# RWKV block multiplied by an expert-choice mixture of experts, with residual

A Trainium2 kernel in Tile, and a series of changes to it. Each change is traced through the code, then its result is given.

A first loop over 16 batches normalizes each one and writes its router logits into `prob`. `route()` applies the softmax, finds each expert's threshold bit by bit over 30 bits, and writes `gate`. For each batch `recurrent` computes the time-mix and channel-mix parts, with scans on VectorE and projections on TensorE, and `experts` runs eight gated MLPs, multiplies their Silu by the recurrent result, adds `x` and stores. Tiles of one tag share a fixed number of slots: three for `act`, two each for `x`, `xnT` and `x0`, one for `hp`. Data dependences and the release of slots order the engines, and the eight PSUM banks are split 2, 3, 2 and 1 over four pools.

## The inputs

The reference program's inputs, by name, type and shape:

~~~text
L0_attn_x: float32 [16, 512, 256]
L0_attn_ln0_w: float32 [256]
L0_attn_ln0_b: float32 [256]
L0_attn_ln1_w: float32 [256]
L0_attn_ln1_b: float32 [256]
L0_attn_ln2_w: float32 [256]
L0_attn_ln2_b: float32 [256]
L0_attn_time_decay: float32 [256]
L0_attn_time_first: float32 [256]
L0_attn_tmk: float32 [256]
L0_attn_tmv: float32 [256]
L0_attn_tmr: float32 [256]
L0_attn_Wk: float32 [256, 256]
L0_attn_Wv: float32 [256, 256]
L0_attn_Wr: float32 [256, 256]
L0_attn_Wo: float32 [256, 256]
L0_attn_cmk: float32 [256]
L0_attn_cmr: float32 [256]
L0_attn_Wfk: float32 [1024, 256]
L0_attn_Wfr: float32 [256, 256]
L0_attn_Wfv: float32 [256, 1024]
L0_ffn_Wg: float32 [256, 8]
L0_ffn_W1: float32 [8, 256, 512]
L0_ffn_W2: float32 [8, 512, 256]
~~~

## The kernel

This version passes the check below.

~~~python
from contextlib import ExitStack
import concourse.bass as bass
import concourse.tile as tile
from concourse import mybir
from concourse.masks import make_identity
from concourse._compat import with_exitstack
F32 = mybir.dt.float32
I32 = mybir.dt.int32
AF = mybir.ActivationFunctionType
ALU = mybir.AluOpType
AX = mybir.AxisListType
PSUM = bass.MemoryType.PSUM
EPS = 1e-5
P = 128
VECS = ["ln1_w", "ln1_b", "ln2_w", "ln2_b", "time_decay", "time_first", "tmk", "tmv", "tmr", "cmk", "cmr"]
@with_exitstack
def rwkv_times_moe_kernel(ctx: ExitStack, tc: tile.TileContext, a, out: bass.AP):
    nc = tc.nc
    x = a["x"]
    B, T, C = x.shape
    E = a["Wg"].shape[1]
    F = a["W1"].shape[2]
    H = a["WfkT"].shape[1]
    NJ = T // P
    NC = C // P
    NF = F // P
    NH = H // P
    NT = B * NJ
    CAP = max(1, B * T // E)
    assert B * E == P and NC == 2 and NF == 4 and NH == 8 and T == 512
    const = ctx.enter_context(tc.tile_pool(name="const", bufs=1))
    work = ctx.enter_context(tc.tile_pool(name="work", bufs=1))
    pp_tr = ctx.enter_context(tc.tile_pool(name="pp_tr", bufs=2, space=PSUM))
    pp_mm = ctx.enter_context(tc.tile_pool(name="pp_mm", bufs=3, space=PSUM))
    pp_ot = ctx.enter_context(tc.tile_pool(name="pp_ot", bufs=2, space=PSUM))
    pp_sm = ctx.enter_context(tc.tile_pool(name="pp_sm", bufs=1, space=PSUM))
    ident = const.tile([P, P], F32, name="ident")
    make_identity(nc, ident)
    eps_t = const.tile([P, 1], F32, name="eps_t")
    nc.vector.memset(eps_t, EPS)
    lag = const.tile([P, P], I32, name="lag")
    nc.gpsimd.iota(lag, [[1, P]], base=0, channel_multiplier=-1)
    same = const.tile([P, P], F32, name="same")
    before = const.tile([P, P], F32, name="before")
    lagm = const.tile([P, P], I32, name="lagm")
    nc.vector.tensor_single_scalar(lagm, lag, E - 1, ALU.bitwise_and)
    nc.vector.tensor_scalar(same, lagm, 0.0, None, ALU.is_equal)
    nc.vector.tensor_scalar(before, lag, 0.0, None, ALU.is_gt)
    nc.vector.tensor_tensor(before, before, same, ALU.mult)
    order = const.tile([P, E], F32, name="order")
    for e in range(E):
        nc.vector.memset(order[:, e : e + 1], float(E - e))
    wg = const.tile([P, NC, E], F32, name="wg")
    nc.sync.dma_start(wg, a["Wg"].rearrange("(c p) e -> p c e", p=P))
    NV = len(VECS)
    rows = const.tile([NV * NC, P], F32, name="rows")
    for i, n in enumerate(VECS):
        nc.scalar.dma_start(rows[i * NC : (i + 1) * NC, :], a[n].rearrange("(c p) -> c p", p=P))
    ln0w = const.tile([P, C], F32, name="ln0w")
    ln0b = const.tile([P, C], F32, name="ln0b")
    nc.scalar.dma_start(ln0w, a["ln0_w"].partition_broadcast(P))
    nc.scalar.dma_start(ln0b, a["ln0_b"].partition_broadcast(P))
    cols = const.tile([P, NV * NC], F32, name="cols")
    ps_c = pp_sm.tile([P, NV * NC], F32, tag="sm", name="ps_c")
    nc.tensor.transpose(ps_c, rows, ident[: NV * NC, : NV * NC])
    nc.vector.tensor_copy(cols, ps_c)
    rest = const.tile([P, NV * NC], F32, name="rest")
    nc.vector.tensor_scalar(rest, cols, -1.0, 1.0, ALU.mult, ALU.add)
    i_td = VECS.index("time_decay") * NC
    wcol = const.tile([P, NC], F32, name="wcol")
    nc.scalar.activation(wcol, cols[:, i_td : i_td + NC], AF.Exp)
    nc.vector.tensor_scalar(wcol, wcol, -1.0, None, ALU.mult)
    def col(name, h, of=cols):
        i = VECS.index(name) * NC + h
        return of[:, i : i + 1]
    def weight(name, n_in, n_out):
        t = const.tile([P, n_in, n_out], F32, name=f"{name}_sb")
        nc.gpsimd.dma_start(t, a[name].rearrange("(c p) o -> p c o", p=P))
        return t
    wk = weight("WkT", NC, C)
    wv = weight("WvT", NC, C)
    wr = weight("WrT", NC, C)
    wo = weight("WoT", NC, C)
    wfk = weight("WfkT", NC, H)
    wfr = weight("WfrT", NC, C)
    wfv = weight("WfvT", NH, C)
    w1 = const.tile([P, E, NC, F], F32, name="w1_sb")
    w2 = const.tile([P, E, NF, C], F32, name="w2_sb")
    for e in range(E):
        nc.gpsimd.dma_start(w1[:, e], a["W1"][e].rearrange("(c p) f -> p c f", p=P))
        nc.gpsimd.dma_start(w2[:, e], a["W2"][e].rearrange("(c p) d -> p c d", p=P))
    mv_all = const.tile([P, NT, 2], F32, name="mv_all")
    rs_all = const.tile([P, NT], F32, name="rs_all")
    prob = const.tile([P, NT, E], F32, name="prob")
    gate = const.tile([P, NT, E], F32, name="gate")
    def load_x(b, name):
        t = work.tile([P, NJ, C], F32, tag="x", bufs=2, name=f"{name}{b}")
        nc.sync.dma_start(t, x[b].rearrange("(j p) c -> p j c", p=P))
        return t
    def ln_stats(src, mv, rs, name):
        st = work.tile([P, NJ, 6], F32, tag="st", bufs=2, name=f"st_{name}")
        for j in range(NJ):
            nc.vector.bn_stats(st[:, j, :], src[:, j, :])
        for j in range(NJ):
            nc.vector.bn_aggr(mv[:, j, :], st[:, j, :])
        sd = work.tile([P, NJ], F32, tag="sd", bufs=2, name=f"sd_{name}")
        nc.scalar.activation(sd, mv[:, :, 1], AF.Sqrt, bias=eps_t)
        nc.vector.reciprocal(rs, sd)
    def normalize(dst, src, mv, rs):
        for j in range(NJ):
            nc.vector.tensor_scalar(
                dst[:, j, :], src[:, j, :], mv[:, j, 0:1], rs[:, j : j + 1], ALU.subtract, ALU.mult
            )
    def transposed(src, h, name):
        ps = pp_tr.tile([P, T], F32, tag="tr", name=f"{name}_{h}")
        for j in range(NJ):
            nc.tensor.transpose(ps[:, j * P : (j + 1) * P], src[:, j, h * P : (h + 1) * P], ident)
        return ps
    def normalized_x(b, xt, name):
        g = slice(b * NJ, (b + 1) * NJ)
        xn = work.tile([P, NJ, C], F32, tag="tok", bufs=2, name=f"xn_{name}{b}")
        normalize(xn, xt, mv_all[:, g, :], rs_all[:, g])
        xnT = work.tile([P, NC, T], F32, tag="xnT", bufs=2, name=f"xnT_{name}{b}")
        for h in range(NC):
            ps = transposed(xn, h, f"xnps_{name}{b}")
            nc.any.tensor_copy(xnT[:, h, :], ps)
        return xn, xnT
    for b in range(B):
        g = slice(b * NJ, (b + 1) * NJ)
        xt = load_x(b, "xa")
        ln_stats(xt, mv_all[:, g, :], rs_all[:, g], f"a{b}")
        _, xnT = normalized_x(b, xt, "a")
        lg = pp_sm.tile([P, NJ, E], F32, tag="sm", name=f"lg{b}")
        for j in range(NJ):
            for h in range(NC):
                nc.tensor.matmul(
                    lg[:, j, :], lhsT=xnT[:, h, j * P : (j + 1) * P], rhs=wg[:, h, :],
                    start=(h == 0), stop=(h == NC - 1),
                )
        nc.vector.tensor_copy(prob.rearrange("p (j b) e -> p j b e", b=B)[:, :, b, :], lg)
    def over_e(t):
        return t[:, :, None].to_broadcast([P, NT, E])
    def route():
        buf = work.tile([P, 4, T], F32, tag="act", bufs=3, name="route_buf")
        red = work.tile([P, NT], F32, tag="red", name="red")
        nc.vector.tensor_reduce(red, prob, AX.X, ALU.max)
        nc.vector.tensor_tensor(prob, prob, over_e(red), ALU.subtract)
        nc.scalar.activation(prob, prob, AF.Exp)
        nc.vector.tensor_reduce(red, prob, AX.X, ALU.add)
        nc.vector.reciprocal(red, red)
        nc.vector.tensor_tensor(prob, prob, over_e(red), ALU.mult)
        pe = buf[:, 0, :]
        ps = pp_tr.tile([P, T], F32, tag="tr", name="ps_pe")
        for j in range(NJ):
            nc.tensor.transpose(ps[:, j * P : (j + 1) * P], prob[:, j * B : (j + 1) * B, :], ident)
        nc.vector.tensor_copy(pe, ps)
        junk = buf[:, 1, :]
        thr = const.tile([P, 1], I32, name="thr")
        nc.vector.memset(thr, 0)
        for bit in range(29, -1, -1):
            cand = work.tile([P, 1], I32, tag="cand", bufs=2, name=f"cand{bit}")
            cnt = work.tile([P, 1], F32, tag="cnt", bufs=2, name=f"cnt{bit}")
            enough = work.tile([P, 1], I32, tag="enough", bufs=2, name=f"enough{bit}")
            nc.vector.tensor_single_scalar(cand, thr, 1 << bit, ALU.bitwise_or)
            nc.vector.tensor_scalar(junk, pe, cand.bitcast(F32), None, ALU.is_ge, ALU.add, accum_out=cnt)
            total = pp_sm.tile([P, 1], F32, tag="sm", name=f"total{bit}")
            nc.tensor.matmul(total, lhsT=same, rhs=cnt, start=True, stop=True)
            nc.vector.tensor_scalar(enough, total, float(CAP), None, ALU.is_ge)
            nc.vector.copy_predicated(thr, enough, cand)
        thr_f = thr.bitcast(F32)
        gt = buf[:, 1, :]
        eq = buf[:, 2, :]
        n_gt = work.tile([P, 1], F32, tag="n_gt", name="n_gt")
        n_eq = work.tile([P, 1], F32, tag="n_eq", name="n_eq")
        nc.vector.tensor_scalar(gt, pe, thr_f, None, ALU.is_gt, ALU.add, accum_out=n_gt)
        nc.vector.tensor_scalar(eq, pe, thr_f, None, ALU.is_equal, ALU.add, accum_out=n_eq)
        room = work.tile([P, 1], F32, tag="room", name="room")
        tot = pp_sm.tile([P, 1], F32, tag="sm", name="tot_gt")
        nc.tensor.matmul(tot, lhsT=same, rhs=n_gt, start=True, stop=True)
        nc.vector.tensor_scalar(room, tot, -1.0, float(CAP), ALU.mult, ALU.add)
        prior = work.tile([P, 1], F32, tag="prior", name="prior")
        tot2 = pp_sm.tile([P, 1], F32, tag="sm", name="tot_eq")
        nc.tensor.matmul(tot2, lhsT=before, rhs=n_eq, start=True, stop=True)
        nc.vector.tensor_copy(prior, tot2)
        rank = buf[:, 3, :]
        nc.vector.tensor_tensor_scan(rank, eq, eq, prior, ALU.add, ALU.max)
        nc.vector.scalar_tensor_tensor(eq, rank, room, eq, ALU.is_le, ALU.mult)
        nc.vector.tensor_tensor(gt, gt, eq, ALU.add)
        sel = buf[:, 2, :].rearrange("p (t e) -> p t e", e=E)
        ps2 = pp_tr.tile([P, T], F32, tag="tr", name="ps_sel")
        for j in range(NJ):
            nc.tensor.transpose(ps2[:, j * P : (j + 1) * P], gt[:, j * P : (j + 1) * P], ident)
        nc.vector.tensor_copy(buf[:, 2, :], ps2)
        anys = work.tile([P, NT], F32, tag="red", name="anys")
        nc.vector.tensor_reduce(anys, sel, AX.X, ALU.max)
        nc.vector.tensor_scalar(anys, anys, -1.0, 1.0, ALU.mult, ALU.add)
        nc.vector.tensor_tensor(sel, sel, over_e(anys), ALU.max)
        score = buf[:, 3, :].rearrange("p (t e) -> p t e", e=E)
        nc.vector.tensor_tensor(score, prob, sel, ALU.mult)
        nc.vector.scalar_tensor_tensor(score, sel, -1.0, score, ALU.add, ALU.add)
        best = work.tile([P, NT], F32, tag="best", name="best")
        nc.vector.tensor_reduce(best, score, AX.X, ALU.max)
        nc.vector.tensor_tensor(sel, score, over_e(best), ALU.is_equal)
        nc.vector.tensor_tensor(sel, sel, order[:, None, :].to_broadcast([P, NT, E]), ALU.mult)
        first = work.tile([P, NT], F32, tag="red", name="first")
        nc.vector.tensor_reduce(first, sel, AX.X, ALU.max)
        nc.vector.tensor_tensor(sel, sel, over_e(first), ALU.is_equal)
        nc.vector.tensor_tensor(gate, sel, over_e(best), ALU.mult)
    def f4(name):
        return work.tile([P, NC, T], F32, tag="f4", bufs=6, name=name)
    def shifted_norm(src, mv, rs, wname, bname, name):
        n = work.tile([P, NJ, C], F32, tag="tok", bufs=2, name=f"n_{name}")
        normalize(n, src, mv, rs)
        hp = work.tile([P, NC, T + 1], F32, tag="hp", bufs=1, name=f"hp_{name}")
        nc.gpsimd.memset(hp[:, :, 0:1], 0.0)
        for h in range(NC):
            ps = transposed(n, h, f"nps_{name}")
            nc.scalar.activation(hp[:, h, 1:], ps, AF.Identity, bias=col(bname, h), scale=col(wname, h))
        return hp
    def mix(hp, tm, name):
        m = f4(f"mix_{name}")
        for h in range(NC):
            nc.scalar.mul(m[:, h, :], hp[:, h, 0:T], col(tm, h, rest))
            nc.vector.scalar_tensor_tensor(
                m[:, h, :], hp[:, h, 1:], col(tm, h), m[:, h, :], ALU.mult, ALU.add
            )
        return m
    def project(w, src, o, name):
        ps = pp_mm.tile([P, T], F32, tag="mm", name=name)
        for h in range(NC):
            nc.tensor.matmul(
                ps, lhsT=w[:, h, o * P : (o + 1) * P], rhs=src[:, h, :], start=(h == 0), stop=(h == NC - 1)
            )
        return ps
    def wkv(kT, vT, h, name):
        k, v = kT[:, h, :], vT[:, h, :]
        w, u = wcol[:, h : h + 1], col("time_first", h)
        def seq(tag, first):
            t = work.tile([P, T + 1], F32, tag=tag, name=f"{tag}_{name}")
            nc.gpsimd.memset(t[:, 0:1], first)
            return t
        pp, aa, bb = seq("pp", -1e38), seq("aa", 0.0), seq("bb", 0.0)
        pp0, aa0, bb0 = pp[:, 0:T], aa[:, 0:T], bb[:, 0:T]
        nc.vector.tensor_tensor_scan(pp[:, 1:], w.to_broadcast([P, T]), k, -1e38, ALU.add, ALU.max)
        ee = work.tile([P, 2, T], F32, tag="ee", bufs=2, name=f"ee_{name}")
        nc.vector.scalar_tensor_tensor(ee[:, 0, :], pp0, w, pp[:, 1:], ALU.add, ALU.subtract)
        nc.vector.tensor_tensor(ee[:, 1, :], k, pp[:, 1:], ALU.subtract)
        nc.scalar.activation(ee, ee, AF.Exp)
        ff = work.tile([P, 2, T], F32, tag="ee", bufs=2, name=f"ff_{name}")
        nc.vector.scalar_tensor_tensor(ff[:, 1, :], k, u, pp0, ALU.add, ALU.max)
        nc.vector.tensor_tensor(ff[:, 0, :], pp0, ff[:, 1, :], ALU.subtract)
        nc.vector.scalar_tensor_tensor(ff[:, 1, :], k, u, ff[:, 1, :], ALU.add, ALU.subtract)
        nc.scalar.activation(ff, ff, AF.Exp)
        ev = pp0
        nc.gpsimd.tensor_tensor(ev, ee[:, 1, :], v, ALU.mult)
        nc.vector.tensor_tensor_scan(bb[:, 1:], ee[:, 0, :], ee[:, 1, :], 0.0, ALU.mult, ALU.add)
        nc.vector.tensor_tensor_scan(aa[:, 1:], ee[:, 0, :], ev, 0.0, ALU.mult, ALU.add)
        nc.gpsimd.tensor_tensor(v, ff[:, 1, :], v, ALU.mult)
        nc.vector.tensor_tensor(bb0, ff[:, 0, :], bb0, ALU.mult)
        nc.vector.tensor_tensor(bb0, bb0, ff[:, 1, :], ALU.add)
        nc.vector.tensor_tensor(aa0, ff[:, 0, :], aa0, ALU.mult)
        nc.vector.tensor_tensor(v, v, aa0, ALU.add)
        nc.vector.reciprocal(bb0, bb0)
        nc.vector.tensor_tensor(v, v, bb0, ALU.mult)
    def token_major(lhsT_of, w, n, j, ps, jj):
        for c in range(n):
            nc.tensor.matmul(
                ps[:, jj, :], lhsT=lhsT_of(c, j), rhs=w[:, c, :], start=(c == 0), stop=(c == n - 1)
            )
    def recurrent(b):
        xt = load_x(b, "xc")
        xn, xnT = normalized_x(b, xt, "c")
        mv = work.tile([P, 3, NJ, 2], F32, tag="mv", bufs=2, name=f"mv{b}")
        rs = work.tile([P, 3, NJ], F32, tag="rs", bufs=2, name=f"rs{b}")
        ln_stats(xn, mv[:, 0], rs[:, 0], f"c{b}_0")
        x0 = work.tile([P, NJ, C], F32, tag="x0", bufs=2, name=f"x0_{b}")
        normalize(x0, xn, mv[:, 0], rs[:, 0])
        nc.gpsimd.tensor_tensor(x0, x0, ln0w[:, None, :].to_broadcast([P, NJ, C]), ALU.mult)
        nc.gpsimd.tensor_tensor(x0, x0, ln0b[:, None, :].to_broadcast([P, NJ, C]), ALU.add)
        ln_stats(x0, mv[:, 1], rs[:, 1], f"c{b}_1")
        hp = shifted_norm(x0, mv[:, 1], rs[:, 1], "ln1_w", "ln1_b", f"1_{b}")
        xk = mix(hp, "tmk", f"k{b}")
        kT = f4(f"kT{b}")
        for o in range(NC):
            nc.scalar.copy(kT[:, o, :], project(wk, xk, o, f"k_{b}_{o}"))
        xv = mix(hp, "tmv", f"v{b}")
        vT = f4(f"vT{b}")
        for o in range(NC):
            nc.vector.tensor_copy(vT[:, o, :], project(wv, xv, o, f"v_{b}_{o}"))
        xr = mix(hp, "tmr", f"r{b}")
        srT = f4(f"srT{b}")
        for o in range(NC):
            nc.scalar.activation(srT[:, o, :], project(wr, xr, o, f"r_{b}_{o}"), AF.Sigmoid)
        for h in range(NC):
            wkv(kT, vT, h, f"{b}_{h}")
        nc.gpsimd.tensor_tensor(vT, vT, srT, ALU.mult)
        for j0 in range(0, NJ, 2):
            ps = pp_ot.tile([P, 2, C], F32, tag="ot", name=f"o_{b}_{j0}")
            for jj in range(2):
                token_major(lambda c, j: vT[:, c, j * P : (j + 1) * P], wo, NC, j0 + jj, ps, jj)
            nc.vector.tensor_tensor(x0[:, j0 : j0 + 2, :], x0[:, j0 : j0 + 2, :], ps, ALU.add)
        ln_stats(x0, mv[:, 2], rs[:, 2], f"c{b}_2")
        hp2 = shifted_norm(x0, mv[:, 2], rs[:, 2], "ln2_w", "ln2_b", f"2_{b}")
        xk2 = mix(hp2, "cmk", f"k2{b}")
        xr2 = mix(hp2, "cmr", f"r2{b}")
        kf = []
        for q in range(NH // 4):
            t = work.tile([P, 4, T], F32, tag="act", bufs=3, name=f"kf{b}_{q}")
            for o in range(4):
                nc.scalar.activation(t[:, o, :], project(wfk, xk2, q * 4 + o, f"f_{b}_{q}_{o}"), AF.Relu)
            nc.gpsimd.tensor_tensor(t, t, t, ALU.mult)
            kf.append(t)
        for j0 in range(0, NJ, 2):
            psr = pp_ot.tile([P, 2, C], F32, tag="ot", name=f"fr_{b}_{j0}")
            for jj in range(2):
                token_major(lambda c, j: xr2[:, c, j * P : (j + 1) * P], wfr, NC, j0 + jj, psr, jj)
            fr = work.tile([P, 2, C], F32, tag="fr", bufs=2, name=f"frs_{b}_{j0}")
            nc.scalar.activation(fr, psr, AF.Sigmoid)
            psv = pp_ot.tile([P, 2, C], F32, tag="ot", name=f"kv_{b}_{j0}")
            for jj in range(2):
                token_major(lambda c, j: kf[c // 4][:, c % 4, j * P : (j + 1) * P], wfv, NH, j0 + jj, psv, jj)
            nc.vector.tensor_tensor(fr, fr, psv, ALU.mult)
            nc.vector.tensor_tensor(x0[:, j0 : j0 + 2, :], x0[:, j0 : j0 + 2, :], fr, ALU.add)
        return xt, xnT, x0
    def experts(b, xt, xnT, s):
        acc = work.tile([P, NJ, C], F32, tag="acc", bufs=1, name=f"acc{b}")
        for e in range(E):
            act = work.tile([P, NF, T], F32, tag="act", bufs=3, name=f"act{b}_{e}")
            for f in range(NF):
                nc.scalar.activation(act[:, f, :], project(w1[:, e], xnT, f, f"h_{b}_{e}_{f}"), AF.Gelu)
            for j0 in range(0, NJ, 2):
                ps = pp_ot.tile([P, 2, C], F32, tag="ot", name=f"y_{b}_{e}_{j0}")
                for jj in range(2):
                    token_major(lambda c, j: act[:, c, j * P : (j + 1) * P], w2[:, e], NF, j0 + jj, ps, jj)
                for jj in range(2):
                    j = j0 + jj
                    gt = gate[:, j * B + b, e : e + 1]
                    if e == 0:
                        nc.vector.tensor_scalar(acc[:, j, :], ps[:, jj, :], gt, None, ALU.mult)
                    else:
                        nc.vector.scalar_tensor_tensor(
                            acc[:, j, :], ps[:, jj, :], gt, acc[:, j, :], ALU.mult, ALU.add
                        )
        nc.scalar.activation(acc, acc, AF.Silu)
        nc.gpsimd.tensor_tensor(s, s, acc, ALU.mult)
        nc.gpsimd.tensor_tensor(s, s, xt, ALU.add)
        nc.sync.dma_start(out[b].rearrange("(j p) c -> p j c", p=P), s)
    route()
    ready = recurrent(0)
    for b in range(B):
        nxt = recurrent(b + 1) if b + 1 < B else None
        experts(b, *ready)
        ready = nxt
_OUTS = [((16, 512, 256), "float32")]
_TRANSPOSED = ["Wk", "Wv", "Wr", "Wo", "Wfk", "Wfr", "Wfv"]
_PLAIN = ["x", "ln0_w", "ln0_b"] + VECS
def kernel(**inputs):
    import numpy as _np
    import concourse.bacc as _bacc
    import concourse.tile as _tile
    from concourse import mybir as _mybir
    from concourse.bass_utils import run_bass_kernel_spmd as _run
    given = {n: _np.asarray(inputs[f"L0_attn_{n}"]) for n in _PLAIN}
    given |= {f"{n}T": _np.asarray(inputs[f"L0_attn_{n}"]).T for n in _TRANSPOSED}
    given |= {n: _np.asarray(inputs[f"L0_ffn_{n}"]) for n in ("Wg", "W1", "W2")}
    nc = _bacc.Bacc("TRN2", target_bir_lowering=False, num_devices=1)
    arrays, args = {}, {}
    for name, v in given.items():
        v = _np.ascontiguousarray(v)
        arrays[f"in_{name}_dram"] = v
        args[name] = nc.dram_tensor(f"in_{name}_dram", v.shape, _mybir.dt.from_np(v.dtype), kind="ExternalInput").ap()
    outs = []
    for i, (shape, dtype) in enumerate(_OUTS):
        dt = _mybir.dt.from_np(_np.dtype(dtype))
        outs.append(nc.dram_tensor(f"out_{i}_dram", shape, dt, kind="ExternalOutput").ap())
    with _tile.TileContext(nc) as tc:
        rwkv_times_moe_kernel(tc, args, outs[0])
    r = _run(nc, [arrays], core_ids=[0])
    return r.results[0]["out_0_dram"]
~~~

## The check

Each version is built for the chip and then run in the instruction-level simulator with its race detector on. The run must end, and the outputs must be finite and agree with the reference within bounds. A version can fail by a data race (a PSUM bank conflict among them), a semaphore race, a deadlock, NaN or inf, wrong values, a read of memory that it has not written, or a refusal by the build. The simulator fills memory that was never written with NaN and refuses most reads of bytes that still belong to an earlier tile. Tile gives a tile its slot at its first write; tiles of one tag take their slots in the order in which the code first writes them, while other ready work may be reordered; a deadlock over slots is found when the kernel is built.

## Change 1, to the kernel above

~~~diff
--- before.py
+++ after.py
@@ -125,7 +125,7 @@
             ps = transposed(xn, h, f"xnps_{name}{b}")
             nc.any.tensor_copy(xnT[:, h, :], ps)
         return xn, xnT
-    for b in range(B):
+    def logits(b):
         g = slice(b * NJ, (b + 1) * NJ)
         xt = load_x(b, "xa")
         ln_stats(xt, mv_all[:, g, :], rs_all[:, g], f"a{b}")
@@ -167,6 +167,8 @@
             nc.tensor.matmul(total, lhsT=same, rhs=cnt, start=True, stop=True)
             nc.vector.tensor_scalar(enough, total, float(CAP), None, ALU.is_ge)
             nc.vector.copy_predicated(thr, enough, cand)
+            if bit % 2 == 0:
+                yield
         thr_f = thr.bitcast(F32)
         gt = buf[:, 1, :]
         eq = buf[:, 2, :]
@@ -267,7 +269,7 @@
             nc.tensor.matmul(
                 ps[:, jj, :], lhsT=lhsT_of(c, j), rhs=w[:, c, :], start=(c == 0), stop=(c == n - 1)
             )
-    def recurrent(b):
+    def recurrent(b, done):
         xt = load_x(b, "xc")
         xn, xnT = normalized_x(b, xt, "c")
         mv = work.tile([P, 3, NJ, 2], F32, tag="mv", bufs=2, name=f"mv{b}")
@@ -279,6 +281,7 @@
         nc.gpsimd.tensor_tensor(x0, x0, ln0b[:, None, :].to_broadcast([P, NJ, C]), ALU.add)
         ln_stats(x0, mv[:, 1], rs[:, 1], f"c{b}_1")
         hp = shifted_norm(x0, mv[:, 1], rs[:, 1], "ln1_w", "ln1_b", f"1_{b}")
+        yield
         xk = mix(hp, "tmk", f"k{b}")
         kT = f4(f"kT{b}")
         for o in range(NC):
@@ -291,8 +294,10 @@
         srT = f4(f"srT{b}")
         for o in range(NC):
             nc.scalar.activation(srT[:, o, :], project(wr, xr, o, f"r_{b}_{o}"), AF.Sigmoid)
+        yield
         for h in range(NC):
             wkv(kT, vT, h, f"{b}_{h}")
+            yield
         nc.gpsimd.tensor_tensor(vT, vT, srT, ALU.mult)
         for j0 in range(0, NJ, 2):
             ps = pp_ot.tile([P, 2, C], F32, tag="ot", name=f"o_{b}_{j0}")
@@ -301,6 +306,7 @@
             nc.vector.tensor_tensor(x0[:, j0 : j0 + 2, :], x0[:, j0 : j0 + 2, :], ps, ALU.add)
         ln_stats(x0, mv[:, 2], rs[:, 2], f"c{b}_2")
         hp2 = shifted_norm(x0, mv[:, 2], rs[:, 2], "ln2_w", "ln2_b", f"2_{b}")
+        yield
         xk2 = mix(hp2, "cmk", f"k2{b}")
         xr2 = mix(hp2, "cmr", f"r2{b}")
         kf = []
@@ -321,7 +327,7 @@
                 token_major(lambda c, j: kf[c // 4][:, c % 4, j * P : (j + 1) * P], wfv, NH, j0 + jj, psv, jj)
             nc.vector.tensor_tensor(fr, fr, psv, ALU.mult)
             nc.vector.tensor_tensor(x0[:, j0 : j0 + 2, :], x0[:, j0 : j0 + 2, :], fr, ALU.add)
-        return xt, xnT, x0
+        done[b] = xt, xnT, x0
     def experts(b, xt, xnT, s):
         acc = work.tile([P, NJ, C], F32, tag="acc", bufs=1, name=f"acc{b}")
         for e in range(E):
@@ -341,16 +347,26 @@
                         nc.vector.scalar_tensor_tensor(
                             acc[:, j, :], ps[:, jj, :], gt, acc[:, j, :], ALU.mult, ALU.add
                         )
+            yield
         nc.scalar.activation(acc, acc, AF.Silu)
         nc.gpsimd.tensor_tensor(s, s, acc, ALU.mult)
         nc.gpsimd.tensor_tensor(s, s, xt, ALU.add)
         nc.sync.dma_start(out[b].rearrange("(j p) c -> p j c", p=P), s)
-    route()
-    ready = recurrent(0)
+    def together(main, other):
+        for _ in main:
+            next(other, None)
+        for _ in other:
+            pass
+    def in_turn(*gens):
+        for g in gens:
+            yield from g
+    done = {}
     for b in range(B):
-        nxt = recurrent(b + 1) if b + 1 < B else None
-        experts(b, *ready)
-        ready = nxt
+        logits(b)
+    together(route(), in_turn(recurrent(0, done), recurrent(1, done)))
+    for b in range(B):
+        other = recurrent(b + 1, done) if 1 <= b < B - 1 else iter(())
+        together(experts(b, *done.pop(b)), other)
 _OUTS = [((16, 512, 256), "float32")]
 _TRANSPOSED = ["Wk", "Wv", "Wr", "Wo", "Wfk", "Wfr", "Wfv"]
 _PLAIN = ["x", "ln0_w", "ln0_b"] + VECS
~~~

The change turns `route`, `recurrent` and `experts` into generators and uses `together` to alternate `route` with `recurrent(0)` and `recurrent(1)`, then each `experts(b)` from the second to the last but one with `recurrent(b + 1)`. Two things are to be checked: whether `route_buf` and the `kf` tiles of both recurrences fit the three `act` slots, and whether the two `x`, `xnT` and `x0` slots cover every batch held in `done`.

`route_buf` takes its slot at `nc.vector.tensor_copy(pe, ps)` and keeps it to the tail of `route`. With `if bit % 2 == 0:` the 30-trip loop yields 15 times, so `together` calls `next` 15 times. A recurrence has 5 yields, and both `kf` tiles are filled and read in its last stretch. Call 6 does this for batch 0 and call 11 for batch 1, whose slots are freed by batch 0's `wfv` matmuls alone. One plus two is three. In `experts` each `act` tile is written and read within one `e`, and `kf` lives between two of them.

All `xa` tiles have their readers before `route` starts. The first `together` leaves batches 0 and 1 in `done`: two `xt`, two `xnT`, two `x0`. For `b = 0` the partner is `iter(())`, so `experts(0)` issues its last reads of its three tiles before `recurrent(2)` writes its first. After that only `b` and `b + 1` are live. `1 <= b < B - 1` supplies batches 2 to 15, and `together` completes each before `done.pop(b)`.

Verdict: it passes the check.

Result: the version passed the check.

## Change 2, on top of change 1

~~~diff
--- before.py
+++ after.py
@@ -281,7 +281,6 @@
         nc.gpsimd.tensor_tensor(x0, x0, ln0b[:, None, :].to_broadcast([P, NJ, C]), ALU.add)
         ln_stats(x0, mv[:, 1], rs[:, 1], f"c{b}_1")
         hp = shifted_norm(x0, mv[:, 1], rs[:, 1], "ln1_w", "ln1_b", f"1_{b}")
-        yield
         xk = mix(hp, "tmk", f"k{b}")
         kT = f4(f"kT{b}")
         for o in range(NC):
@@ -294,10 +293,8 @@
         srT = f4(f"srT{b}")
         for o in range(NC):
             nc.scalar.activation(srT[:, o, :], project(wr, xr, o, f"r_{b}_{o}"), AF.Sigmoid)
-        yield
         for h in range(NC):
             wkv(kT, vT, h, f"{b}_{h}")
-            yield
         nc.gpsimd.tensor_tensor(vT, vT, srT, ALU.mult)
         for j0 in range(0, NJ, 2):
             ps = pp_ot.tile([P, 2, C], F32, tag="ot", name=f"o_{b}_{j0}")
@@ -316,6 +313,7 @@
                 nc.scalar.activation(t[:, o, :], project(wfk, xk2, q * 4 + o, f"f_{b}_{q}_{o}"), AF.Relu)
             nc.gpsimd.tensor_tensor(t, t, t, ALU.mult)
             kf.append(t)
+        yield
         for j0 in range(0, NJ, 2):
             psr = pp_ot.tile([P, 2, C], F32, tag="ot", name=f"fr_{b}_{j0}")
             for jj in range(2):
~~~

The change removes the yields in `recurrent` after `hp`, `srT` and each `wkv`, and adds one between the filling of `kf` and the loop that reads it. Two things are to be checked: whether both `kf` tiles, held across that yield, leave an `act` slot for the next `act` tile of `experts`, and whether `route_buf` and the `kf` tiles of both recurrences fit three slots.

With two yields left, a recurrence has three stretches: up to `hp2`, up to the filled `kf`, and the loop that reads it. In `experts(b)` call 1 of `next` follows `e = 0` and call 2, which fills `kf`, follows `e = 1`. The `act` tiles of those two rounds already have their last readers, the `w2` matmuls, earlier in the code. Two slots go to `kf` and the third to the tile of `e = 2`, whose Gelu writes and matmuls need nothing from `kf`. Its `pp_ot` tiles are first written before `psr`, so both groups drain. Call 3 then reads `kf` before `e = 3`.

`route_buf` is live from `nc.vector.tensor_copy(pe, ps)` to the tail, and `route` yields 15 times. Call 2 fills batch 0's pair, call 3 reads it and starts batch 1, call 4 fills batch 1's pair in the slots that call 3 freed, and call 5 ends. Meanwhile the bit loop asks only for `cand`, `cnt`, `enough` and `total`. One plus two fits three slots.

Verdict: it passes the check.

Result: the version passed the check.

## Change 3, on top of change 1

~~~diff
--- before.py
+++ after.py
@@ -167,7 +167,7 @@
             nc.tensor.matmul(total, lhsT=same, rhs=cnt, start=True, stop=True)
             nc.vector.tensor_scalar(enough, total, float(CAP), None, ALU.is_ge)
             nc.vector.copy_predicated(thr, enough, cand)
-            if bit % 2 == 0:
+            if bit % 4 == 0:
                 yield
         thr_f = thr.bitcast(F32)
         gt = buf[:, 1, :]
@@ -316,6 +316,7 @@
                 nc.scalar.activation(t[:, o, :], project(wfk, xk2, q * 4 + o, f"f_{b}_{q}_{o}"), AF.Relu)
             nc.gpsimd.tensor_tensor(t, t, t, ALU.mult)
             kf.append(t)
+        yield
         for j0 in range(0, NJ, 2):
             psr = pp_ot.tile([P, 2, C], F32, tag="ot", name=f"fr_{b}_{j0}")
             for jj in range(2):
~~~

The change makes `route` yield on every fourth `bit` instead of every second, and adds a yield in `recurrent` after `kf` is filled. Two things are to be checked: whether the `act` slots suffice while `kf` is held across the new yield beside `route_buf` or an `act` tile, and whether `together` completes `recurrent(1)` before `done.pop` when `route` yields fewer times.

A recurrence now has 6 yields and takes 7 calls of `next`. `if bit % 4 == 0:` holds for bits 28, 24, 20, 16, 12, 8, 4 and 0, so `route` yields 8 times. Call 6 fills batch 0's two `kf` tiles beside `route_buf`, which makes three `act` slots; call 7 reads them. Between those calls the bit loop first writes only `cand`, `cnt`, `enough` and `total`. In `experts(b)` call 6 follows `e = 5`, whose `act` tile already has its readers. The tile of `e = 6` takes the third slot, its matmuls need nothing from `kf`, and call 7 then reads `kf` before `e = 7`.

Call 7 also starts `recurrent(1)` and call 8 brings it to the yield after `srT`. The tail of `route` follows, with the last uses of `route_buf`. Then `for _ in other:` runs both `wkv` steps, `hp2`, the `kf` fill and its readers, and `done[b] = xt, xnT, x0` is executed for batch 1. `together` returns only after that, so `done.pop(b)` finds both entries.

Verdict: it passes the check.

Result: the version passed the check.

## Change 4, on top of change 1

~~~diff
--- before.py
+++ after.py
@@ -316,6 +316,7 @@
                 nc.scalar.activation(t[:, o, :], project(wfk, xk2, q * 4 + o, f"f_{b}_{q}_{o}"), AF.Relu)
             nc.gpsimd.tensor_tensor(t, t, t, ALU.mult)
             kf.append(t)
+        yield
         for j0 in range(0, NJ, 2):
             psr = pp_ot.tile([P, 2, C], F32, tag="ot", name=f"fr_{b}_{j0}")
             for jj in range(2):
~~~

The change adds one yield in `recurrent`, after both `kf` tiles are filled and before the loop that reads them with `wfv`. Two things are to be checked: whether the next `act` tile of `experts` can get one of three slots while both `kf` tiles await their readers, and whether `route_buf` can stay live while the `kf` tiles of `recurrent(0)` and `recurrent(1)` take their slots.

With the new yield a recurrence has 6 yields and takes 7 calls of `next`. `experts(b)` yields 8 times, once per `e`. Call 6 follows `e = 5` and fills both `kf` tiles. The `act` tiles up to `e = 5` already have their last readers, the `w2` matmuls, earlier in the code, so `kf` takes two slots and the tile of `e = 6` the third. That tile is written by Gelu from `w1` and `xnT` and read by its own matmuls; none of these waits on `kf`. Its `pp_ot` tiles come before `psr` in the code and drain. Call 7 reads `kf`, and `e = 7` finds free slots.

`route` yields 15 times with `route_buf` live throughout. Batch 0's pair is filled at call 6 and read at call 7, batch 1's is filled at call 12 and read at call 13. The second pair needs only the slots that the `wfv` matmuls of call 7 release, and the bit loop first writes no `act` tile between. One slot for `route_buf` and two for `kf` make three.

Verdict: it passes the check.

Result: the version passed the check.

## Change 5, on top of change 4

~~~diff
--- before.py
+++ after.py
@@ -141,6 +141,9 @@
     def over_e(t):
         return t[:, :, None].to_broadcast([P, NT, E])
     def route():
+        for b in range(B):
+            logits(b)
+            yield
         buf = work.tile([P, 4, T], F32, tag="act", bufs=3, name="route_buf")
         red = work.tile([P, NT], F32, tag="red", name="red")
         nc.vector.tensor_reduce(red, prob, AX.X, ALU.max)
~~~

The change puts a loop over `logits(b)`, with a yield after each, at the start of `route()`, and keeps the driver's own `logits` loop. Two things are to be checked: whether each `logits(b)` inside `route` can get its `x` and `xnT` slots beside the tiles that `recurrent(0)` and `recurrent(1)` keep for `experts`, and whether `prob` holds every batch's logits when the softmax starts.

The tag `x` has `bufs=2`. `route()` now yields once after each `logits(b)`, and each yield lets `recurrent` advance by one of its 7 stretches. Call 1 follows `logits(0)` and loads the `xc` tile of batch 0. Call 7 follows `logits(6)`, ends `recurrent(0)` and loads the `xc` tile of batch 1. Next comes `logits(7)`, whose `load_x(b, "xa")` needs an `x` slot while both are taken.

The slot of batch 0 is released after `nc.gpsimd.tensor_tensor(s, s, xt, ALU.add)` in `experts(0)`. That needs `acc`, which needs `gate`. `gate` is written at the end of `route` from `prob`, after the softmax has read all of `prob`, including the copy in `logits(7)`. That copy needs the load that waits, so the circle closes; batch 1's slot waits on the same `gate`. `xnT` is equally short with two slots, but `load_x` asks first.

`prob` is complete in code order: all 16 rounds inside `route` precede `nc.vector.tensor_reduce(red, prob, AX.X, ALU.max)`. That very order makes the softmax wait for round 7.

Verdict: it deadlocks.

Result: the version deadlocked.

~~~text
DeadlockException: Deadlock detected!
Tile xa7_1507 (needed by I-1508, InstDMACopy from kernel.py::98) is waiting for a slot of tag 'x' of pool 'work' (bufs=2); all of that tag's slots are held by xc0_875, xc1_1435.
Tile hp_1_2_2857 (needed by I-2858, InstMemset from kernel.py::220) is waiting for a slot of tag 'hp' of pool 'work' (bufs=1); all of that tag's slots are held by hp_2_1_1799.
Tile pp_2_1_3056 (needed by I-3057, InstMemset from kernel.py::245) is waiting for a slot of tag 'pp' of pool 'work' (bufs=1); all of that tag's slots are held by pp_2_0_2991.
Tile aa_2_1_3058 (needed by I-3059, InstMemset from kernel.py::245) is waiting for a slot of tag 'aa' of pool 'work' (bufs=1); all of that tag's slots are held by aa_2_0_2993.
[cut]
~~~
